# A change to a kernel

A Trainium2 kernel in raw Bass. Each change is traced through the code before it is run; then its result is given, and at the end why.

## The inputs

From the reference program:

~~~python
kernel_name = 'mk_gps_d1_gnn_r32_6d92fe'
~~~

The reference program's inputs, by name, type and shape:

~~~text
x: float32 [625, 1024]
src: int32 [10000]
dst: int32 [10000]
L0_gnn_W: float32 [4, 1024, 256]
L0_gnn_a_l: float32 [4, 256]
L0_gnn_a_r: float32 [4, 256]
L0_mix_w_qkv: float32 [1024, 3072]
L0_mix_w_o: float32 [1024, 1024]
L0_ffn_weight: float32 [1024, 1024]
L0_ffn_bias: float32 [1024]
~~~

## The kernel

This version passes the check below. Parts that the changes do not touch are left out, as marked.

~~~python
import concourse.bass as bass
from concourse import mybir
from contextlib import ExitStack
def gps_layer(nc, x, edges, a_lr, weights, ffn_weights, bias, out):
    f32, f32r, bf16 = mybir.dt.float32, mybir.dt.float32r, mybir.dt.bfloat16
    f16, i16, i32, fp8 = mybir.dt.float16, mybir.dt.int16, mybir.dt.int32, mybir.dt.float8e4
    ALU, ACT = mybir.AluOpType, mybir.ActivationFunctionType
    AX = mybir.AxisListType
    ds = bass.ds
    N, D = x.shape
    P = 125
    NT = N // P
    KT = D // 128
    HEADS, F = 4, 256
    CH = 512
    DK, PAIR = 64, 128
    NPAIR = D // PAIR
    HP = NPAIR // 2
    E = edges.shape[1]
    ET = E // P
    SEG = ET // NT
    RING = SEG // 2
    STATS_AT = [0, 1, 2, 3, 5, 6, 6, 7, 7]
    QUAD = 4
    HALF = (N + 1) // 2 + 1
    NPAD = 2 * ((N + 1) // 2)
    BASE = 4096
    GROUP_SEGS = [(0, 1), (2, 3), (4,)]
    NG = len(GROUP_SEGS)
    assert max(len(g) for g in GROUP_SEGS) * SEG * P < BASE and NT * P == N and ET * P == E
    MAGIC = 12582912.0
    NEG = -1.0e38
    NEG_FLOOR = -4.0e37
    SLOPE, LN_EPS, DEN_EPS = 0.2, 1e-5, 1e-6
    Z_CH, KV_CH, Q_CH = 2, 4, 2
    RQ = (Z_CH + KV_CH) * KT
    UPS = 2 * NT
    NU = D // CH * KT
    ctx = ExitStack()
    with ctx:
        base = (nc.sbuf_base + 31) // 32 * 32
        AREA = 60480
        RAW, WHI, WLO = 126016, 134208, 142400
        KVO, CNT, MSK, ELB, GAT = 150592, 154752, 161024, 167296, 172320
        PHI, TERN, TMP, FRAW, IOTA, END = 174752, 184992, 193184, 203424, 207520, 208800
        ctx.enter_context(nc.sbuf_tensor("arena", [128, END], mybir.dt.uint8))
        def at(name, shape, dtype, offset):
            return nc.alloc_sbuf_tensor_at(name, shape, dtype, offset=base + offset)
        def sb(name, shape, dtype=f32):
            return ctx.enter_context(nc.sbuf_tensor(name, shape, dtype))
# ... lines 51 to 53 left out
        z_hi = at("z_hi", [P, NT, D], f32r, AREA)
        z_lo = at("z_lo", [P, NT, D], f32r, AREA + 20480)
# ... lines 56 to 61 left out
        alr = at("alr", [P, 2, D], f32, AREA + 48512)
# ... lines 63 to 76 left out
        el_rows = at("el_rows", [P, 2, N], f32, ELB)
        q_t = at("q_t", [128, NPAIR, N], f32, CNT)
        packed = at("packed", [P, NG, NT, HALF], f32, GAT)
        score = at("score", [P, 2, N], f32, GAT)
        exp_a = at("exp_a", [P, N], f32, GAT + 5024)
        exp_b = at("exp_b", [P, N], f32, GAT + 7552)
        prob = at("prob", [P, 2, N], f32, GAT + 10080)
        pt_hi = at("pt_hi", [P, NT, P], f32r, GAT + 15104)
        pt_lo = at("pt_lo", [P, NT, P], f32r, GAT + 17632)
        diag = at("diag", [P, 2, NT, P], f32, GAT + 10080)
        junk = at("junk", [P, F], f32, GAT)
        centred = at("centred", [P, NT, D], f32, RAW)
        phi_q = at("phi_q", [P, NT, CH], f32, PHI)
        f_raw = at("f_raw", [128, 2, CH], f32, FRAW)
        above = at("above", [128, 2, CH], fp8, IOTA)
        bias_sb = at("bias_sb", [P, D], f32, PHI)
        quant_t = at("quant_t", [128, 2, KT, 128], bf16, PHI + 4096)
        tmp = at("tmp", [P, NT, CH], f32, TMP)
        unpack = at("unpack", [P, NT, HALF], f32, TMP)
        rows = at("rows", [P, 2, D], f32, TMP)
        iota = at("iota", [P, NPAD], f16, IOTA)
        ident = sb("ident", [128, 128])
        ones = sb("ones", [128, 128])
# ... lines 100 to 103 left out
        elr = sb("elr", [P, NT, 2 * HEADS])
        sm = sb("sm", [P, UPS, 6])
        ssum = sb("ssum", [P, UPS])
        rsum = sb("rsum", [P, UPS])
        den = sb("den", [P, 2, 2 * NPAIR])
        amax = sb("amax", [P, NT + 1])
        gmax = sb("gmax", [1, 1])
        abs_sum = sb("abs_sum", [128, NU + 1])
        scales = sb("scales", [128, 8])
        ps = ctx.enter_context(nc.psum_tensor("ps", [128, 8, 512], f32))
        pt_ps = ps[:, 5:7, :].rearrange("p b (c q) -> p (b c) q", q=128)
        AGG = 7
        def sem(name):
            return ctx.enter_context(nc.semaphore(name))
        edges_in, alr_in, bias_in = sem("edges_in"), sem("alr_in"), sem("bias_in")
        row_t_in = sem("row_t_in")
        x_in = [sem(f"x_in{t}") for t in range(NT)]
        raw_in = [sem(f"raw_in{s}") for s in range(QUAD)]
        f_in = [sem(f"f_in{s}") for s in range(2)]
        consts = sem("consts")
# ... lines 124 to 128 left out
        ln_a, ln_std = sem("ln_a"), sem("ln_std")
        row_mid, row_ready, row_t = sem("row_mid"), sem("row_ready"), sem("row_t")
        act_ready = sem("act_ready")
        up = sem("up")
        w_hi_ready, w_ready = sem("w_hi_ready"), sem("w_ready")
        w_used = sem("w_used")
        proj_done = sem("proj_done")
        z_hi_ready, z_used = sem("z_hi_ready"), sem("z_used")
        el = sem("el")
        el_ps, el_free = sem("el_ps"), sem("el_free")
        st = sem("st")
        exps = sem("exps")
        pr = sem("pr")
        pt_done, pt_hi_ready, pt_ready = sem("pt_done"), sem("pt_hi_ready"), sem("pt_ready")
        agg_done, agg_free = sem("agg_done"), sem("agg_free")
        rs = sem("rs")
        kq_copy, kq_min, kq_exp, kq_ready = sem("kq_copy"), sem("kq_min"), sem("kq_exp"), sem("kq_ready")
        ones_v, kv_done, kv_free = sem("ones_v"), sem("kv_done"), sem("kv_free")
        qt_done, qt_free = sem("qt_done"), sem("qt_free")
        f_abs, fscale, fs_ps = sem("f_abs"), sem("fscale"), sem("fs_ps")
        f_above, f_tern = sem("f_above"), sem("f_tern")
        num_done, at_v, attn_ready = sem("num_done"), sem("at_v"), sem("attn_ready")
        attn_t, attn_hi, attn_lo = sem("attn_t"), sem("attn_hi"), sem("attn_lo")
        wo_done, x1, centred_in = sem("wo_done"), sem("x1"), sem("centred_in")
        gm, gm_ps = sem("gm"), sem("gm_ps")
        quant, quant_ps, quant_ready = sem("quant"), sem("quant_ps"), sem("quant_ready")
        biased, ffn_done, y_ready, stored = sem("biased"), sem("ffn_done"), sem("y_ready"), sem("stored")
        X1S = 14
        LNS = 10
        ELS = 4
        EL0 = 1 + Z_CH * NT * ELS
        QT_STEP = 2 * KT - NT
        TERN_FIRST = 6
        NUNIT = HEADS * NT
        UNIT_STEPS = [5, 6, 7, 9, 10, 11, 12, 13, 14, 15]
        EL_STEP = 3
        def unit(u):
            return u // NT, u % NT
        def stream_q(i):
            return RQ + i if i < QUAD else RQ + QUAD + 2 * (i - QUAD) + 1
        def stream_o(i):
            return RQ + QUAD + 2 * i if i < NU - QUAD else RQ + NU + i
        NSTREAM = RQ + 2 * NU
        EARLY = RQ + QUAD
        block = ctx.enter_context(nc.Block())
        @block.sync
        def _(sp):
            sp.dma_start(edge_i[:], edges.rearrange("a (p t) -> p a t", p=P)).then_inc(edges_in, 16)
            for t in range(NT):
                sp.dma_start(x_sb[:, t, :], x[t * P:(t + 1) * P, :]).then_inc(x_in[t], 16)
            for s in range(QUAD):
                sp.dma_start(w_raw[:, s, :], weights[s]).then_inc(raw_in[s], 16)
            sp.dma_start(alr[:], bass.AP(a_lr.tensor, 0, [[0, P], [1, 2 * D]])).then_inc(alr_in, 16)
            def load_quad(q):
                for s in range(QUAD):
                    sp.wait_ge(w_ready, q * QUAD + (s + 1 - QUAD))
                    sp.dma_start(w_raw[:, s, :], weights[ds(q * QUAD + s, 1)].rearrange("a p n -> p (a n)"))\
                      .then_inc(raw_in[s], 16)
            for s in range(2):
                sp.dma_start(f_raw[:, s, :], ffn_weights[s]).then_inc(f_in[s], 16)
            with sp.Fori(1, NU // 2) as h:
                for s in range(2):
                    sp.wait_ge(f_abs, h * 2 + (s - 1))
                    sp.dma_start(f_raw[:, s, :], ffn_weights[ds(h * 2 + s, 1)].rearrange("a p n -> p (a n)"))\
                      .then_inc(f_in[s], 16)
            for s in range(2):
                sp.wait_ge(f_abs, NU + s - 1)
                sp.dma_start(f_raw[:, s, :], ffn_weights[s]).then_inc(f_in[s], 16)
            QA = EARLY // QUAD + 1
            with sp.Fori(1, QA) as q:
                load_quad(q)
            with sp.Fori(QA, NSTREAM // QUAD) as q:
                load_quad(q)
                for s in range(2):
                    u = (q - QA) * 2 + (s + 2)
                    sp.wait_ge(f_tern, u - 1)
                    sp.dma_start(f_raw[:, s, :], ffn_weights[ds(u, 1)].rearrange("a p n -> p (a n)"))\
                      .then_inc(f_in[s], 16)
            for u in range(2 + 2 * (NSTREAM // QUAD - QA), NU):
                sp.wait_ge(f_tern, u - 1)
                sp.dma_start(f_raw[:, u % 2, :], ffn_weights[u]).then_inc(f_in[u % 2], 16)
            sp.wait_ge(qt_done, 2 * NT)
            sp.dma_start(bias_sb[:], bass.AP(bias.tensor, 0, [[0, P], [1, D]])).then_inc(bias_in, 16)
            for t in range(NT):
                for c in range(2):
                    sp.wait_ge(y_ready, 2 * t + c + 1)
                    sp.dma_start(out[t * P:(t + 1) * P, c * CH:(c + 1) * CH],
                                 x_sb[:, t, c * CH:(c + 1) * CH]).then_inc(stored, 16)
            sp.wait_ge(stored, 16 * 2 * NT)
        @block.gpsimd
        def _(pool):
            pool.iota(iota[:], [[1, NPAD]], base=0, channel_multiplier=0,
                      allow_small_or_imprecise_dtypes=True).then_inc(consts, 1)
            pool.memset(zeros[:], 0.0).then_inc(consts, 1)
            pool.memset(ones[:], 1.0).then_inc(consts, 1)
            pool.memset(ident[:], 0.0).then_inc(consts, 1)
            pool.wait_ge(consts, 4)
            pool.affine_select(out=ident[:], in_=ident[:], compare_op=ALU.not_equal, fill=1.0, base=0,
                               pattern=[[-1, 128]], channel_multiplier=1).then_inc(consts, 1)
            pool.memset(kv_blocks[:], 0.0).then_inc(kv_zero, 1)
            def lo_quad(q):
                for s in range(QUAD):
                    pool.wait_ge(w_hi_ready, q * QUAD + (s + 1))
                    pool.tensor_tensor(w_lo[:, s, :], w_raw[:, s, :], w_hi[:, s, :].bitcast(f32),
                                       ALU.subtract).then_inc(w_ready, 1)
            lo_quad(0)
            for t in range(NT):
                for b in range(2):
                    pool.wait_ge(row_t_in, 2 * t + b + 1)
                    sl = (slice(None), slice(4 * b, 4 * b + 4), slice(t * P, (t + 1) * P))
                    pool.tensor_tensor(act_lo[sl], row_t_sb[:, b, :, :], act_hi[sl].bitcast(f32),
                                       ALU.subtract).then_inc(act_ready, 1)
            with pool.Fori(1, EARLY // QUAD) as q:
                lo_quad(q)
            def lo_q(i):
                pool.wait_ge(w_hi_ready, stream_q(i) + 1)
                pool.tensor_tensor(w_lo[:, i % QUAD, :], w_raw[:, stream_q(i) % QUAD, :],
                                   w_hi[:, i % QUAD, :].bitcast(f32), ALU.subtract).then_inc(w_ready, 1)
            def lo_o(i):
                c, k = i // KT, i % KT
                pool.wait_ge(w_hi_ready, stream_o(i) + 1)
                pool.tensor_tensor(wo_lo[:, k, c * CH:(c + 1) * CH], w_raw[:, stream_o(i) % QUAD, :],
                                   wo_hi[:, k, c * CH:(c + 1) * CH].bitcast(f32),
                                   ALU.subtract).then_inc(w_ready, 1)
# ... lines 253 to 261 left out
        def _(act):
            def hi_unit(slot):
                act.activation(w_hi[:, slot, :], w_raw[:, slot, :], ACT.Copy).then_inc(w_hi_ready, 1)
            def row(t):
                act.wait_ge(ln_a, LNS * t + 5)
                act.activation(ln[:, t, 1:2], ln[:, t, 0:1], ACT.Sqrt).then_inc(ln_std, 1)
                if t >= 2:
                    act.wait_ge(row_t, 2 * (t - 1))
                act.activation(rows[:, t % 2, :], x_sb[:, t, :], ACT.Identity, bias=ln[:, t, 7:8]).then_inc(row_mid, 1)
                act.wait_ge(row_mid, t + 1)
                act.wait_ge(ln_a, LNS * (t + 1))
                act.activation(rows[:, t % 2, :], rows[:, t % 2, :], ACT.Identity, scale=ln[:, t, 6:7])\
                   .then_inc(row_ready, 1)
            def split_rows(t):
                for b in range(2):
                    src = pt_ps[:, 4 * b:4 * b + 4, :P]
                    act.wait_ge(row_t, 2 * t + b + 1)
                    act.activation(act_hi[:, 4 * b:4 * b + 4, t * P:(t + 1) * P], src, ACT.Copy)
                    if t >= 1:
                        act.wait_ge(act_ready, 2 * (t - 1) + b + 1)
                    act.activation(row_t_sb[:, b, :, :], src, ACT.Copy).then_inc(row_t_in, 1)
            def copy_counts(g):
                for nt in range(NT):
                    act.wait_ge(count_done, g * NT + nt + 1)
                    act.activation(packed[:, g, nt, :], ps[:P, nt, :HALF], ACT.Copy).then_inc(bank_free, 1)
            def abs_of(pair):
                for u in (2 * pair, 2 * pair + 1):
                    act.wait_ge(f_in[u % 2], 16 * (u // 2 + 1))
                    act.activation(f_raw[:, u % 2, :], f_raw[:, u % 2, :], ACT.Abs,
                                   accum_out=abs_sum[:, u:u + 1]).then_inc(f_abs, 1)
            row(0)
            for s in range(QUAD):
# ... lines 294 to 307 left out
            copy_counts(2)
            def step_split(ci, k, q):
                s = k % QUAD
                act.wait_ge(raw_in[s], q * 16 + 16)
                if k < KT - 1:
                    act.wait_ge(w_used, ci * (KT - 1) + (k + 1))
                else:
                    act.wait_ge(proj_done, ci * NT + NT)
                hi_unit(s)
            with act.Fori(0, Z_CH) as c:
                for k in range(KT - 1):
                    step_split(c, k, c * 2 + (k // QUAD + 1))
                for nt in range(NT):
                    act.wait_ge(proj_done, c * NT + (nt + 1))
                    act.wait_ge(z_used, c * NT + (nt + 1))
                    act.activation(tmp[:, nt, :], ps[:P, nt, :], ACT.Copy).then_inc(bank_free, 1)
                step_split(c, KT - 1, c * 2 + 2)
                for nt in range(NT):
                    act.wait_ge(bank_free, (c + NG) * NT + (nt + 1))
                    act.activation(z_hi[:, nt, ds(c * CH, CH)], tmp[:, nt, :], ACT.Copy).then_inc(z_hi_ready, 1)
            def phi(dst, ci, round_, between=None):
                def exp(nt):
                    act.wait_ge(kq_min, round_ * NT + (nt + 1))
                    act.activation(dst[:, nt, :], dst[:, nt, :], ACT.Exp).then_inc(kq_exp, 1)
                for nt in range(NT):
                    act.wait_ge(proj_done, ci * NT + (nt + 1))
                    act.wait_ge(kq_ready, round_ * NT + (nt + 1))
                    act.activation(tmp[:, nt, :], ps[:P, nt, :], ACT.Copy).then_inc(bank_free, 1)
                    if nt >= 1:
                        exp(nt - 1)
                if between:
                    between()
                exp(NT - 1)
            def exps_of(u, un):
                b = u % 2
                act.wait_ge(st, un * 6 + 6)
                act.wait_ge(pr, un * 2 + 1)
                act.activation(exp_a[:], score[:, b, :], ACT.Exp, bias=sm[:, u, 2:3]).then_inc(exps, 1)
                act.activation(exp_b[:], score[:, b, :], ACT.Exp, bias=sm[:, u, 3:4], scale=SLOPE).then_inc(exps, 1)
            with act.Fori(0, 2) as j:
                for g in range(2 * KT):
                    if g == EL_STEP + 1:
                        for a in range(2):
                            act.wait_ge(el_ps, j * 2 + (a + 1))
                            act.activation(el_rows[:, a, :].rearrange("p (c q) -> p c q", q=P),
                                           pt_ps[:P, 0:NT, :P], ACT.Copy).then_inc(el_free, 1)
                        exps_of(0, j * UPS)
                    if g in UNIT_STEPS:
                        u = UNIT_STEPS.index(g)
                        act.wait_ge(pt_done, j * UPS + (u + 1))
                        act.wait_ge(agg_done, j * UPS + (u + 1))
                        act.activation(pt_hi[:], pt_ps[:P, 0:NT, :P], ACT.Copy).then_inc(pt_hi_ready, 1)
                        if u + 1 < UPS:
                            exps_of(u + 1, j * UPS + (u + 1))
                    def split():
                        ci = j * 2 + (Z_CH + g // KT)
                        step_split(ci, g % KT, ci * 2 + (g % KT // QUAD + 1))
                    if g == KT - 1:
                        phi(k_sb, j * 2 + Z_CH, j, split)
                    elif g == 2 * KT - 1:
                        for nt in range(NT):
                            act.wait_ge(proj_done, (j * 2 + (Z_CH + 1)) * NT + (nt + 1))
                            act.wait_ge(ones_v, 1)
                            act.wait_ge(kv_done, j * 2 + 1)
                            act.activation(v_sb[:, nt, :, 0:PAIR],
                                           ps[:P, nt, :].rearrange("p (r f) -> p r f", f=PAIR),
                                           ACT.Copy).then_inc(bank_free, 1)
                        split()
                    else:
                        split()
            def hi_at(dst, pos):
                act.wait_ge(raw_in[pos % QUAD], 16 * (pos // QUAD + 1))
                act.activation(dst, w_raw[:, pos % QUAD, :], ACT.Copy).then_inc(w_hi_ready, 1)
            def hi_q(i):
                ci, k = Z_CH + KV_CH + i // KT, i % KT
                if i + QUAD < NU:
                    if k < KT - 1:
                        act.wait_ge(w_used, ci * (KT - 1) + k + 1)
                    else:
                        act.wait_ge(proj_done, ci * NT + NT)
                    hi_at(w_hi[:, i % QUAD, :], stream_q(i + QUAD))
            def copy_q_t(i):
                c, t = i // NT, i % NT
                act.wait_ge(qt_done, i + 1)
                act.activation(q_t[:, HP * c:HP * c + HP, t * P:(t + 1) * P],
                               pt_ps[:, 4 * (i % 2):4 * (i % 2) + 4, :P], ACT.Copy).then_inc(qt_free, 1)
            act.wait_ge(agg_done, NUNIT + 1)
            act.wait_ge(kv_done, 2 * 2 + 1)
            for i in range(NU):
                ci = Z_CH + KV_CH + i // KT
                hi_at(wo_hi[:, i % KT, i // KT * CH:(i // KT + 1) * CH], stream_o(i))
                if i % KT == KT - 1:
                    phi(phi_q, ci, 2 + i // KT, lambda: hi_q(i))
                else:
                    hi_q(i)
                if i >= QT_STEP:
                    copy_q_t(i - QT_STEP)
            for i in range(NT, 2 * NT):
                copy_q_t(i)
            def second_ln(t):
                act.wait_ge(x1, X1S * t + 7)
                act.activation(centred[:, t, :], x_sb[:, t, :], ACT.Identity, bias=ln[:, t, 7:8]).then_inc(centred_in, 1)
                act.activation(ln[:, t, 1:2], ln[:, t, 0:1], ACT.Sqrt).then_inc(ln_std, 1)
            for t in range(NT):
                for b in range(2):
                    act.wait_ge(attn_t, 2 * t + b + 1)
                    act.activation(act_hi[:, 4 * b:4 * b + 4, t * P:(t + 1) * P],
                                   ps[:, 4 + b, :].rearrange("p (c q) -> p c q", q=128)[:, :, :P],
                                   ACT.Copy).then_inc(attn_hi, 1)
                if t >= 1:
                    second_ln(t - 1)
            second_ln(NT - 1)
            for t in range(NT):
                for b in range(2):
# ... lines 422 to 424 left out
                    act.activation(quant_t[:, t % 2, 4 * b:4 * b + 4, :P],
                                   ps[:, 6 + b, :].rearrange("p (c q) -> p c q", q=128)[:, :, :P],
                                   ACT.Copy, bias=-MAGIC).then_inc(quant_ready, 1)
        @block.vector
        def _(dve):
            def rstd_step(i, c, signal, n):
# ... lines 431 to 434 left out
                elif i == 1:
                    dve.tensor_tensor(c[:, 3:4], c[:, 2:3], c[:, 2:3], ALU.mult).then_inc(signal, 1)
                elif i == 2:
                    dve.tensor_tensor(c[:, 4:5], c[:, 3:4], c[:, 0:1], ALU.mult).then_inc(signal, 1)
                elif i == 3:
                    dve.tensor_scalar(c[:, 5:6], c[:, 4:5], -0.5, 1.5, ALU.mult, ALU.add).then_inc(signal, 1)
# ... lines 441 to 451 left out
            def onehots(n, s):
                dve.wait_ge(oh_used, n * SEG + (s + 1))
                dve.tensor_scalar(onehot_dst[:, s % RING, :], iota[:], dst_f[:, ds(n * SEG + s, 1)], None,
                                  ALU.is_equal).then_inc(oh_ready, 1)
                dve.tensor_scalar(onehot_src[:, s % RING, :], iota[:, :HALF], src_half[:, ds(n * SEG + s, 1)],
                                  src_worth[:, ds(n * SEG + s, 1)], ALU.is_equal, ALU.mult).then_inc(oh_ready, 1)
# ... lines 458 to 475 left out
            def segment(n, rows_at):
                for s in range(SEG):
                    steps = [(t, i) for t, first in rows_at for i, at_ in enumerate(STATS_AT) if first + at_ == s]
                    for t, step in steps:
                        if step == 2:
                            dve.wait_ge(ln_a, t * LNS + 2)
                    onehots(n, s)
                    for t, step in steps:
                        statistics(t, step)
# ... lines 485 to 487 left out
            segment(NT - 1, [])
            dve.wait_ge(f_abs, NU)
            dve.reduce_sum(abs_sum[:, NU:NU + 1], abs_sum[:, :NU], axis=AX.X).then_inc(fscale, 1)
            dve.wait_ge(row_t, 2 * NT)
            ups = 0
            dve.wait_ge(bank_free, NG * NT)
            for g in range(NG):
                pk, un, cs = packed[:, g, :, :], unpack[:], csum[:]
                dve.tensor_scalar(un, pk, -BASE / 2.0 + 48.0, 1.0 / BASE, ALU.add, ALU.mult).then_inc(up, 1)
                ups += 1
                dve.wait_ge(up, ups)
                dve.tensor_scalar(un, un, MAGIC, MAGIC, ALU.add, ALU.subtract).then_inc(up, 1)
                ups += 1
                dve.wait_ge(up, ups)
                dve.scalar_tensor_tensor(pk, un, -float(BASE), pk, ALU.mult, ALU.add).then_inc(up, 1)
                if g == 0:
                    dve.tensor_copy(cs, un).then_inc(up, 1)
# ... lines 505 to 516 left out
                              packed[:, NG - 1, :, :NPAD // 2], ALU.add).then_inc(up, 1)
            ups += 1
            dve.wait_ge(up, ups)
            dve.tensor_scalar(no_edge[:], counts[:], 0.0, NEG, ALU.is_equal, ALU.mult).then_inc(up, 1)
            ups += 1
            dve.wait_ge(up, ups)
            dve.sem_inc(z_used, NT)
            dve.wait_ge(alr_in, 16)
            dve.sem_inc(el, 1)
            with dve.Fori(0, Z_CH) as c:
                for nt in range(NT):
                    for a in range(2):
                        for side in range(2):
                            if a == 0 and side == 0:
                                dve.wait_ge(bank_free, (c + NG) * NT + (nt + 1))
                            dve.wait_ge(el, (c * NT + nt) * ELS + (2 * a + side + 1))
                            dve.scalar_tensor_tensor(
                                out=junk[:], in0=tmp[:, nt, a * F:(a + 1) * F], scalar=1.0,
                                in1=alr[:, side, ds(c * CH + a * F, F)], op0=ALU.mult, op1=ALU.mult,
                                accum_out=elr[:, nt, ds(c * 2 + (side * HEADS + a), 1)]).then_inc(el, 1)
                    dve.wait_ge(el, (c * NT + nt) * ELS + (ELS + 1))
                    dve.wait_ge(z_hi_ready, c * NT + (nt + 1))
                    dve.tensor_tensor(z_lo[:, nt, ds(c * CH, CH)], tmp[:, nt, :],
                                      z_hi[:, nt, ds(c * CH, CH)].bitcast(f32), ALU.subtract).then_inc(z_used, 1)
            dve.wait_ge(z_used, (1 + Z_CH) * NT)
            dve.wait_ge(fs_ps, 1)
            dve.tensor_scalar(scales[:, 0:1], ps[:, 7, 0:1], 1.0 / (D * D), None, ALU.mult).then_inc(fscale, 1)
            dve.wait_ge(fscale, 2)
            dve.tensor_scalar(scales[:, 1:2], scales[:, 0:1], 0.5, None, ALU.mult).then_inc(fscale, 1)
            dve.tensor_scalar(scales[:, 2:3], scales[:, 0:1], -0.5, None, ALU.mult).then_inc(fscale, 1)
            dve.wait_ge(fscale, 4)
            dve.sem_inc(kq_ready, NT)
            dve.memset(v_sb[:, :, :, PAIR:PAIR + 1], 1.0).then_inc(ones_v, 1)
            dve.sem_inc(pr, 1)
            def phi(dst, round_, ci):
                def end(nt):
                    dve.wait_ge(kq_exp, round_ * NT + (nt + 1))
                    dve.scalar_tensor_tensor(dst[:, nt, :], tmp[:, nt, :], 1.0, dst[:, nt, :],
                                             ALU.add, ALU.max).then_inc(kq_ready, 1)
                for nt in range(NT):
                    dve.wait_ge(bank_free, (ci + NG) * NT + (nt + 1))
                    dve.tensor_scalar(dst[:, nt, :], tmp[:, nt, :], 0.0, None, ALU.min).then_inc(kq_min, 1)
                    if nt >= 1:
                        end(nt - 1)
                end(NT - 1)
            def scores(u, j):
                a, dt = unit(u)
                un = j * UPS + u
                er = sm[:, u, 5:6]
                s0 = un * 6
                dve.tensor_scalar(er, elr[:, dt, ds(j * 2 + (HEADS + a), 1)], 0.0, None, ALU.add).then_inc(st, 1)
                dve.tensor_tensor_reduce(
                    out=score[:, u % 2, :], in0=no_edge[:, dt, :N],
                    in1=el_rows[:, a, :], scale=1.0, scalar=2 * NEG,
                    op0=ALU.add, op1=ALU.max, accum_out=sm[:, u, 0:1]).then_inc(st, 1)
                dve.wait_ge(st, s0 + 2)
                dve.tensor_scalar(sm[:, u, 1:2], sm[:, u, 0:1], er, NEG_FLOOR, ALU.add, ALU.max).then_inc(st, 1)
                dve.wait_ge(st, s0 + 3)
                dve.scalar_tensor_tensor(sm[:, u, 4:5], sm[:, u, 1:2], SLOPE, sm[:, u, 1:2],
                                         ALU.mult, ALU.max).then_inc(st, 1)
                dve.wait_ge(st, s0 + 4)
                dve.tensor_tensor(sm[:, u, 2:3], er, sm[:, u, 4:5], ALU.subtract).then_inc(st, 1)
                dve.scalar_tensor_tensor(sm[:, u, 3:4], er, SLOPE, sm[:, u, 4:5],
                                         ALU.mult, ALU.subtract).then_inc(st, 1)
            def probs(u, j):
                a, dt = unit(u)
                un = j * UPS + u
                dve.wait_ge(exps, un * 2 + 2)
                dve.tensor_tensor(exp_a[:], exp_a[:], exp_b[:], ALU.max).then_inc(pr, 1)
                dve.wait_ge(pr, un * 2 + 2)
                dve.tensor_tensor_reduce(out=prob[:, u % 2, :], in0=exp_a[:], in1=counts[:, dt, :N], scale=1.0,
                                         scalar=0.0, op0=ALU.mult, op1=ALU.add,
                                         accum_out=ssum[:, u:u + 1]).then_inc(pr, 1)
            def take(u, j):
                un = j * UPS + u
                dve.wait_ge(pt_hi_ready, un + 1)
                dve.tensor_tensor(pt_lo[:], pt_ps[:P, 0:NT, :P], pt_hi[:].bitcast(f32),
                                  ALU.subtract).then_inc(pt_ready, 1)
            def add_gat(u, j):
                a, dt = unit(u)
                un = j * UPS + u
                dve.tensor_scalar(rsum[:, u:u + 1], ssum[:, u:u + 1], 1e-30, None, ALU.max).then_inc(rs, 1)
                dve.wait_ge(rs, un * 2 + 1)
                dve.reciprocal(rsum[:, u:u + 1], rsum[:, u:u + 1]).then_inc(rs, 1)
                dve.wait_ge(rs, un * 2 + 2)
                dve.wait_ge(agg_done, un + 2)
                cols = ds(j * 2 * F + a * F, F)
                dve.scalar_tensor_tensor(x_sb[:, dt, cols], ps[:P, AGG, :F], rsum[:, u:u + 1],
                                         x_sb[:, dt, cols], ALU.mult, ALU.add).then_inc(agg_free, 1)
            with dve.Fori(0, 2) as j:
                for a in range(2):
                    for s in range(NT):
                        if a == 0 and s == 0:
                            dve.wait_ge(pr, j * (2 * UPS) + 1)
                        dve.tensor_scalar(diag[:, a, s, :], ident[:P, :P], elr[:, s, ds(j * 2 + a, 1)], None,
                                          ALU.mult).then_inc(el, 1)
                dve.wait_ge(up, ups)
                dve.wait_ge(el_free, j * 2 + 2)
                scores(0, j)
                probs(0, j)
                for u in range(UPS):
                    if UNIT_STEPS[u] == KT + 1:
                        phi(k_sb, j, j * 2 + Z_CH)
                    if u + 1 < UPS:
                        scores(u + 1, j)
                    take(u, j)
                    if u + 1 < UPS:
                        probs(u + 1, j)
                    add_gat(u, j)
                for b in range(2):
                    dve.wait_ge(kv_done, j * 2 + (b + 2))
                    dve.wait_ge(kv_zero, 1)
                    for h in range(2):
                        rws = slice(h * DK, (h + 1) * DK)
                        src = ps[rws, 5 + b, :2 * (PAIR + 1)].rearrange("p (r f) -> p r f", f=PAIR + 1)
                        dst = kv_blocks[rws, ds(j * HP + 2 * b, 2), :]
                        dve.tensor_copy(dst[:, :, h * DK:(h + 1) * DK], src[:, :, h * DK:(h + 1) * DK]).then_inc(kv_free, 1)
                        dve.tensor_copy(dst[:, :, PAIR + h:PAIR + h + 1], src[:, :, PAIR:PAIR + 1]).then_inc(kv_free, 1)
            def ternary(u):
                b, c, k = u % 2, u // KT, u % KT
                dve.wait_ge(f_in[b], 16 * ((NU + u) // 2 + 1))
                if u >= 2:
                    dve.wait_ge(f_tern, u - 1)
                dve.tensor_scalar(above[:, b, :], f_raw[:, b, :], scales[:, 1:2], None, ALU.is_gt,
                                  saturate=False).then_inc(f_above, 1)
                dve.wait_ge(f_above, u + 1)
                dve.scalar_tensor_tensor(tern[:, k, c * CH:(c + 1) * CH], f_raw[:, b, :], scales[:, 2:3],
                                         above[:, b, :], ALU.is_lt, ALU.subtract,
                                         saturate=False).then_inc(f_tern, 1)
            for u in range(TERN_FIRST):
                ternary(u)
# ... lines 648 to 651 left out
            PB = [3, 3, 2]
            def attention(t):
                for b, n in enumerate(PB):
                    dve.wait_ge(num_done, 3 * t + b + 1)
                    src = ps[:P, 5 + b, :n * (PAIR + 2)].rearrange("p (r f) -> p r f", f=PAIR + 2)
                    dve.tensor_scalar(den[:, t % 2, 6 * b:6 * b + 2 * n].rearrange("p (r h) -> p r h", h=2),
                                      src[:, :, PAIR:PAIR + 2], DEN_EPS, None, ALU.add).then_inc(at_v, 1)
                dve.wait_ge(at_v, 4 * t + 3)
                dve.reciprocal(den[:, t % 2, :], den[:, t % 2, :]).then_inc(at_v, 1)
# ... lines 661 to 670 left out
            def attn_split(t):
                for b in range(2):
                    dve.wait_ge(attn_hi, 2 * t + b + 1)
                    sl = (slice(None), slice(4 * b, 4 * b + 4), slice(t * P, (t + 1) * P))
                    dve.tensor_tensor(act_lo[sl], ps[:, 4 + b, :].rearrange("p (c q) -> p c q", q=128)[:, :, :P],
                                      act_hi[sl].bitcast(f32), ALU.subtract).then_inc(attn_lo, 1)
# ... lines 677 to 719 left out
            def quantise(t):
                dve.tensor_scalar(rows[:, t % 2, :], centred[:, t, :], ln[:, t, 5:6], 127.0,
                                  ALU.mult, ALU.min).then_inc(quant, 1)
                dve.wait_ge(quant, 3 + 2 * t + 1)
                dve.tensor_scalar(rows[:, t % 2, :], rows[:, t % 2, :], -128.0, MAGIC, ALU.max, ALU.add).then_inc(quant, 1)
            def finish(t):
                dve.wait_ge(biased, t + 1)
                for c in range(2):
                    dve.wait_ge(ffn_done, 2 * t + c + 1)
                    dve.scalar_tensor_tensor(x_sb[:, t, c * CH:(c + 1) * CH], ps[:P, 2 * (t % 2) + c, :],
                                             scales[:P, 5:6], x_sb[:, t, c * CH:(c + 1) * CH],
                                             ALU.mult, ALU.add).then_inc(y_ready, 1)
# ... lines 732 to 739 left out
        def _(pe):
            def three_pass(dst, a, b, first, last):
                pe.matmul(dst, a[0], b[0], start=first, stop=False)
                pe.matmul(dst, a[0], b[1], start=False, stop=False)
                return pe.matmul(dst, a[1], b[0], start=False, stop=last)
            def row_transposes(n):
                pe.wait_ge(row_ready, n + 1)
                for b in range(2):
                    if n > 0:
                        pe.wait_ge(row_t_in, 2 * (n - 1) + b + 1)
                    for c in range(4):
                        last = pe.transpose(pt_ps[:, 4 * b + c, :P],
                                            rows[:, n % 2, (4 * b + c) * 128:(4 * b + c + 1) * 128], ident[:P, :P])
                    last.then_inc(row_t, 1)
            def count(half, end):
                with pe.Fori(half, end) as q:
                    for s in range(RING):
                        pe.wait_ge(oh_ready, q * (2 * RING) + (2 * s + 2))
                        for nt in range(NT):
                            last = pe.matmul(ps[:P, nt, :HALF], onehot_dst[:, s, nt * P:(nt + 1) * P],
                                             onehot_src[:, s, :], start=False, stop=False)
                        last.then_inc(oh_used, 1)
            pe.sem_inc(oh_used, RING)
            pe.wait_ge(consts, 5)
            for g, segs in enumerate(GROUP_SEGS):
# ... lines 765 to 768 left out
                for n in segs:
# ... lines 770 to 777 left out
                    if n == segs[-1]:
                        for nt in range(NT):
                            pe.matmul(ps[:P, nt, :HALF], zeros[:], iota[:, :HALF], start=False,
                                      stop=True).then_inc(count_done, 1)
            pe.wait_ge(act_ready, 2 * NT)
            def step(ci, k, unit_no, slot):
                pe.wait_ge(w_ready, unit_no)
                for nt in range(NT):
                    if k == 0:
                        pe.wait_ge(bank_free, (ci + NG - 1) * NT + (nt + 1))
                    rws = slice(nt * P, (nt + 1) * P)
                    last = three_pass(ps[:P, nt, :], (act_hi[:, k, rws], act_lo[:, k, rws]),
                                      (w_hi[:, slot, :], w_lo[:, slot, :]), k == 0, k == KT - 1)
                    if k == KT - 1:
                        last.then_inc(proj_done, 1)
                if k < KT - 1:
                    last.then_inc(w_used, 1)
            with pe.Fori(0, Z_CH) as c:
                for k in range(KT):
                    step(c, k, c * KT + (k + 1), k % QUAD)
            pe.wait_ge(fscale, 1)
            pe.matmul(ps[:, 7, 0:1], ones[:], abs_sum[:, NU:NU + 1], start=True, stop=True).then_inc(fs_ps, 1)
            pe.sem_inc(kv_done, 1)
            pe.sem_inc(agg_done, 1)
            pe.sem_inc(agg_free, 1)
            pe.sem_inc(kv_free, 1)
            with pe.Fori(0, 2) as j:
                for g in range(2 * KT):
                    u = UNIT_STEPS.index(g) if g in UNIT_STEPS else None
                    if u is not None:
                        a, dt = unit(u)
                        un = j * UPS + u
                        pe.wait_ge(pr, un * 2 + 3)
                        for s in range(NT):
                            last = pe.transpose(pt_ps[:P, s, :P], prob[:, u % 2, s * P:(s + 1) * P], ident[:P, :P])
                        last.then_inc(pt_done, 1)
                    ci = j * 2 + (Z_CH + g // KT)
                    step(ci, g % KT, ci * KT + (g % KT + 1), g % QUAD)
                    if g == EL_STEP:
                        for a in range(2):
                            pe.wait_ge(el, j * (2 * NT) + (EL0 + a * NT + NT))
                            if a == 1:
                                pe.wait_ge(el_free, j * 2 + 1)
                            else:
                                pe.wait_ge(kv_free, j * 8 + 1)
                            for s in range(NT):
                                last = pe.matmul(pt_ps[:P, s, :P], ones[:P, :P], diag[:, a, s, :], start=True, stop=True)
                            last.then_inc(el_ps, 1)
                    if u is not None:
                        pe.wait_ge(pt_ready, un + 1)
                        pe.wait_ge(agg_free, un + 1)
                        cols = ds(j * 2 * F + a * F, F)
                        for s in range(NT):
                            last = three_pass(ps[:P, AGG, :F], (pt_hi[:, s, :], pt_lo[:, s, :]),
                                              (z_hi[:, s, cols], z_lo[:, s, cols]), s == 0, s == NT - 1)
                        last.then_inc(agg_done, 1)
                pe.wait_ge(bank_free, (j * 2 + (Z_CH + 1 + NG)) * NT + NT)
                pe.wait_ge(kq_ready, j * NT + 2 * NT)
                for b in range(2):
                    for r in range(2):
                        pr_ = 2 * b + r
                        for nt in range(NT):
                            last = pe.matmul(ps[:, 5 + b, r * (PAIR + 1):(r + 1) * (PAIR + 1)],
                                             k_sb[:, nt, pr_ * PAIR:(pr_ + 1) * PAIR], v_sb[:, nt, pr_, :],
                                             start=nt == 0, stop=nt == NT - 1)
                    last.then_inc(kv_done, 1)
            def q_transposes(i):
                pe.wait_ge(kq_ready, 3 * NT + i + 1)
                if i >= 2:
                    pe.wait_ge(qt_free, i - 1)
                for r in range(HP):
                    last = pe.transpose(pt_ps[:, 4 * (i % 2) + r, :P], phi_q[:, i % NT, r * 128:(r + 1) * 128],
                                        ident[:P, :P])
                last.then_inc(qt_done, 1)
            for i in range(NU):
                if i == QT_STEP:
                    pe.wait_ge(kv_free, 2 * 8 + 1)
                if i >= QT_STEP:
                    q_transposes(i - QT_STEP)
# ... lines 857 to 859 left out
            def numerator(t):
                for r in range(NPAIR):
                    b, i = r // 3, r % 3
                    last = pe.matmul(ps[:P, 5 + b, i * (PAIR + 2):(i + 1) * (PAIR + 2)],
                                     q_t[:, r, t * P:(t + 1) * P], kv_blocks[:, r, :], start=True, stop=True)
                    if i == 2 or r == NPAIR - 1:
                        last.then_inc(num_done, 1)
            def attn_transposes(t):
                for b in range(2):
                    pe.wait_ge(attn_ready, 6 * (t + 1))
                    for c in range(4):
                        last = pe.transpose(ps[:, 4 + b, c * 128:c * 128 + P],
                                            rows[:, t % 2, (4 * b + c) * 128:(4 * b + c + 1) * 128], ident[:P, :P])
                    last.then_inc(attn_t, 1)
# ... lines 874 to 898 left out
            def quant_transposes(t):
                pe.wait_ge(quant, 3 + 2 * (t + 1))
                for b in range(2):
                    if t > 0:
                        pe.wait_ge(quant_ready, 2 * (t - 1) + b + 1)
                    for c in range(4):
                        last = pe.transpose(ps[:, 6 + b, c * 128:c * 128 + P],
                                            rows[:, t % 2, (4 * b + c) * 128:(4 * b + c + 1) * 128], ident[:P, :P])
                    last.then_inc(quant_ps, 1)
# ... lines 908 to 920 left out
def _units(w):
    rows, cols = w.shape
    return w.reshape(rows // 128, 128, cols // 512, 512).transpose(2, 0, 1, 3).reshape(-1, 128, 512)
# ... lines 924 to 943 left out
def kernel(x, src, dst, L0_gnn_W, L0_gnn_a_l, L0_gnn_a_r, L0_mix_w_qkv, L0_mix_w_o, L0_ffn_weight, L0_ffn_bias):
# ... lines 945 to 953 left out
    args = [nc.dram_tensor(k, v.shape, mybir.dt.from_np(v.dtype), kind="ExternalInput").ap()
            for k, v in arrays.items()]
    out = nc.dram_tensor("out_0", x.shape, mybir.dt.float32, kind="ExternalOutput").ap()
# ... lines 957 to 960 left out
~~~

## The check

Each version is built for the chip and then run in the instruction-level simulator with its race detector on. The run must end, and the outputs must be finite and agree with the reference within bounds. A version can fail by a data race, a semaphore race, a deadlock, NaN or inf, wrong values, a read of memory that it has not written, or a refusal by the build. The simulator fills memory that was never written with NaN and refuses most reads of bytes that still belong to an earlier tile.

## Change 1, to the kernel above

~~~diff
--- before.py
+++ after.py
@@ -83,7 +83,7 @@
         prob = at("prob", [P, 2, N], f32, GAT + 10080)
         pt_hi = at("pt_hi", [P, NT, P], f32r, GAT + 15104)
         pt_lo = at("pt_lo", [P, NT, P], f32r, GAT + 17632)
-        diag = at("diag", [P, 2, NT, P], f32, GAT + 10080)
+        diag = at("diag", [P, 2, NT, P], f32, FRAW)
         junk = at("junk", [P, F], f32, GAT)
         centred = at("centred", [P, NT, D], f32, RAW)
         phi_q = at("phi_q", [P, NT, CH], f32, PHI)
@@ -111,7 +111,7 @@
         abs_sum = sb("abs_sum", [128, NU + 1])
         scales = sb("scales", [128, 8])
         ps = ctx.enter_context(nc.psum_tensor("ps", [128, 8, 512], f32))
-        pt_ps = ps[:, 5:7, :].rearrange("p b (c q) -> p (b c) q", q=128)
+        pt_ps = ps[:, 5:8, :].rearrange("p b (c q) -> p (b c) q", q=128)
         AGG = 7
         def sem(name):
             return ctx.enter_context(nc.semaphore(name))
@@ -135,6 +135,7 @@
         proj_done = sem("proj_done")
         z_hi_ready, z_used = sem("z_hi_ready"), sem("z_used")
         el = sem("el")
+        diag_ready = sem("diag_ready")
         el_ps, el_free = sem("el_ps"), sem("el_free")
         st = sem("st")
         exps = sem("exps")
@@ -156,12 +157,11 @@
         X1S = 14
         LNS = 10
         ELS = 4
-        EL0 = 1 + Z_CH * NT * ELS
         QT_STEP = 2 * KT - NT
         TERN_FIRST = 6
         NUNIT = HEADS * NT
         UNIT_STEPS = [5, 6, 7, 9, 10, 11, 12, 13, 14, 15]
-        EL_STEP = 3
+        EL_STEP = 2
         def unit(u):
             return u // NT, u % NT
         def stream_q(i):
@@ -192,7 +192,7 @@
                     sp.dma_start(f_raw[:, s, :], ffn_weights[ds(h * 2 + s, 1)].rearrange("a p n -> p (a n)"))\
                       .then_inc(f_in[s], 16)
             for s in range(2):
-                sp.wait_ge(f_abs, NU + s - 1)
+                sp.wait_ge(el_ps, 2 * 2)
                 sp.dma_start(f_raw[:, s, :], ffn_weights[s]).then_inc(f_in[s], 16)
             QA = EARLY // QUAD + 1
             with sp.Fori(1, QA) as q:
@@ -325,7 +325,7 @@
                 for nt in range(NT):
                     act.wait_ge(bank_free, (c + NG) * NT + (nt + 1))
                     act.activation(z_hi[:, nt, ds(c * CH, CH)], tmp[:, nt, :], ACT.Copy).then_inc(z_hi_ready, 1)
-            def phi(dst, ci, round_, between=None):
+            def phi(dst, ci, round_, between, interleaved=False):
                 def exp(nt):
                     act.wait_ge(kq_min, round_ * NT + (nt + 1))
                     act.activation(dst[:, nt, :], dst[:, nt, :], ACT.Exp).then_inc(kq_exp, 1)
@@ -333,11 +333,11 @@
                     act.wait_ge(proj_done, ci * NT + (nt + 1))
                     act.wait_ge(kq_ready, round_ * NT + (nt + 1))
                     act.activation(tmp[:, nt, :], ps[:P, nt, :], ACT.Copy).then_inc(bank_free, 1)
-                    if nt >= 1:
+                    if nt >= 1 and interleaved:
                         exp(nt - 1)
-                if between:
-                    between()
-                exp(NT - 1)
+                between()
+                for nt in range(NT - 1 if interleaved else 0, NT):
+                    exp(nt)
             def exps_of(u, un):
                 b = u % 2
                 act.wait_ge(st, un * 6 + 6)
@@ -350,7 +350,7 @@
                         for a in range(2):
                             act.wait_ge(el_ps, j * 2 + (a + 1))
                             act.activation(el_rows[:, a, :].rearrange("p (c q) -> p c q", q=P),
-                                           pt_ps[:P, 0:NT, :P], ACT.Copy).then_inc(el_free, 1)
+                                           pt_ps[:P, a * NT:(a + 1) * NT, :P], ACT.Copy).then_inc(el_free, 1)
                         exps_of(0, j * UPS)
                     if g in UNIT_STEPS:
                         u = UNIT_STEPS.index(g)
@@ -397,7 +397,7 @@
                 ci = Z_CH + KV_CH + i // KT
                 hi_at(wo_hi[:, i % KT, i // KT * CH:(i // KT + 1) * CH], stream_o(i))
                 if i % KT == KT - 1:
-                    phi(phi_q, ci, 2 + i // KT, lambda: hi_q(i))
+                    phi(phi_q, ci, 2 + i // KT, lambda: hi_q(i), i == NU - 1)
                 else:
                     hi_q(i)
                 if i >= QT_STEP:
@@ -523,28 +523,40 @@
             dve.sem_inc(z_used, NT)
             dve.wait_ge(alr_in, 16)
             dve.sem_inc(el, 1)
-            with dve.Fori(0, Z_CH) as c:
+            def take_z(c):
                 for nt in range(NT):
                     for a in range(2):
                         for side in range(2):
                             if a == 0 and side == 0:
                                 dve.wait_ge(bank_free, (c + NG) * NT + (nt + 1))
                             dve.wait_ge(el, (c * NT + nt) * ELS + (2 * a + side + 1))
+                            col = side * HEADS + 2 * c + a
                             dve.scalar_tensor_tensor(
                                 out=junk[:], in0=tmp[:, nt, a * F:(a + 1) * F], scalar=1.0,
-                                in1=alr[:, side, ds(c * CH + a * F, F)], op0=ALU.mult, op1=ALU.mult,
-                                accum_out=elr[:, nt, ds(c * 2 + (side * HEADS + a), 1)]).then_inc(el, 1)
+                                in1=alr[:, side, c * CH + a * F:c * CH + (a + 1) * F], op0=ALU.mult, op1=ALU.mult,
+                                accum_out=elr[:, nt, col:col + 1]).then_inc(el, 1)
                     dve.wait_ge(el, (c * NT + nt) * ELS + (ELS + 1))
                     dve.wait_ge(z_hi_ready, c * NT + (nt + 1))
-                    dve.tensor_tensor(z_lo[:, nt, ds(c * CH, CH)], tmp[:, nt, :],
-                                      z_hi[:, nt, ds(c * CH, CH)].bitcast(f32), ALU.subtract).then_inc(z_used, 1)
-            dve.wait_ge(z_used, (1 + Z_CH) * NT)
+                    dve.tensor_tensor(z_lo[:, nt, c * CH:(c + 1) * CH], tmp[:, nt, :],
+                                      z_hi[:, nt, c * CH:(c + 1) * CH].bitcast(f32), ALU.subtract).then_inc(z_used, 1)
+            def diagonals(j):
+                for a in range(2):
+                    if j > 0:
+                        dve.wait_ge(el_ps, a + 1)
+                    for s in range(NT):
+                        dve.tensor_scalar(diag[:, a, s, :], ident[:P, :P], elr[:, s, 2 * j + a:2 * j + a + 1], None,
+                                          ALU.mult).then_inc(diag_ready, 1)
+            take_z(0)
             dve.wait_ge(fs_ps, 1)
             dve.tensor_scalar(scales[:, 0:1], ps[:, 7, 0:1], 1.0 / (D * D), None, ALU.mult).then_inc(fscale, 1)
+            diagonals(0)
             dve.wait_ge(fscale, 2)
             dve.tensor_scalar(scales[:, 1:2], scales[:, 0:1], 0.5, None, ALU.mult).then_inc(fscale, 1)
             dve.tensor_scalar(scales[:, 2:3], scales[:, 0:1], -0.5, None, ALU.mult).then_inc(fscale, 1)
             dve.wait_ge(fscale, 4)
+            take_z(1)
+            dve.wait_ge(z_used, (1 + Z_CH) * NT)
+            diagonals(1)
             dve.sem_inc(kq_ready, NT)
             dve.memset(v_sb[:, :, :, PAIR:PAIR + 1], 1.0).then_inc(ones_v, 1)
             dve.sem_inc(pr, 1)
@@ -604,22 +616,17 @@
                 dve.scalar_tensor_tensor(x_sb[:, dt, cols], ps[:P, AGG, :F], rsum[:, u:u + 1],
                                          x_sb[:, dt, cols], ALU.mult, ALU.add).then_inc(agg_free, 1)
             with dve.Fori(0, 2) as j:
-                for a in range(2):
-                    for s in range(NT):
-                        if a == 0 and s == 0:
-                            dve.wait_ge(pr, j * (2 * UPS) + 1)
-                        dve.tensor_scalar(diag[:, a, s, :], ident[:P, :P], elr[:, s, ds(j * 2 + a, 1)], None,
-                                          ALU.mult).then_inc(el, 1)
                 dve.wait_ge(up, ups)
                 dve.wait_ge(el_free, j * 2 + 2)
                 scores(0, j)
+                scores(1, j)
                 probs(0, j)
                 for u in range(UPS):
                     if UNIT_STEPS[u] == KT + 1:
                         phi(k_sb, j, j * 2 + Z_CH)
-                    if u + 1 < UPS:
-                        scores(u + 1, j)
                     take(u, j)
+                    if u + 2 < UPS:
+                        scores(u + 2, j)
                     if u + 1 < UPS:
                         probs(u + 1, j)
                     add_gat(u, j)
@@ -792,11 +799,11 @@
                         last.then_inc(proj_done, 1)
                 if k < KT - 1:
                     last.then_inc(w_used, 1)
+            pe.wait_ge(fscale, 1)
+            pe.matmul(ps[:, 7, 0:1], ones[:], abs_sum[:, NU:NU + 1], start=True, stop=True).then_inc(fs_ps, 1)
             with pe.Fori(0, Z_CH) as c:
                 for k in range(KT):
                     step(c, k, c * KT + (k + 1), k % QUAD)
-            pe.wait_ge(fscale, 1)
-            pe.matmul(ps[:, 7, 0:1], ones[:], abs_sum[:, NU:NU + 1], start=True, stop=True).then_inc(fs_ps, 1)
             pe.sem_inc(kv_done, 1)
             pe.sem_inc(agg_done, 1)
             pe.sem_inc(agg_free, 1)
@@ -815,13 +822,15 @@
                     step(ci, g % KT, ci * KT + (g % KT + 1), g % QUAD)
                     if g == EL_STEP:
                         for a in range(2):
-                            pe.wait_ge(el, j * (2 * NT) + (EL0 + a * NT + NT))
-                            if a == 1:
-                                pe.wait_ge(el_free, j * 2 + 1)
+                            pe.wait_ge(diag_ready, j * (2 * NT) + (a * NT + NT))
+                            if a == 0:
+                                pe.wait_ge(kv_free, j * 8 + 1)
                             else:
-                                pe.wait_ge(kv_free, j * 8 + 1)
+                                pe.wait_ge(agg_free, j * UPS + 1)
+                                pe.wait_ge(fscale, 2)
                             for s in range(NT):
-                                last = pe.matmul(pt_ps[:P, s, :P], ones[:P, :P], diag[:, a, s, :], start=True, stop=True)
+                                last = pe.matmul(pt_ps[:P, a * NT + s, :P], ones[:P, :P], diag[:, a, s, :],
+                                                 start=True, stop=True)
                             last.then_inc(el_ps, 1)
                     if u is not None:
                         pe.wait_ge(pt_ready, un + 1)
~~~

### Trace

1. Hunks in order.
 - `diag` moves from GAT+10080 to FRAW (5000 bytes per partition: 2·5·125·4).
 - `pt_ps` widens from banks 5–6 to 5–7 (12 slots of 128 columns).
 - New semaphore `diag_ready`; `EL0` removed; `EL_STEP` 3 to 2.
 - SP: the reload of `f_raw` slots 0 and 1 waits `el_ps` ≥ 4 instead of `f_abs`.
 - ACT `phi`: the exps come after all copies unless `interleaved`; `el_rows` is read from slots `a*NT..`.
 - DVE: `take_z` unrolled, `diagonals(0)` after `take_z(0)`, `diagonals(1)` after `take_z(1)`; `scores` runs two units ahead, after `take(u)`.
 - PE: the scale matmul into bank 7 moves before the Z loop; the EL step uses `diag_ready`, `agg_free`, `fscale`.

2. Bytes of `diag`. FRAW = 203424, and 5000 bytes end at 208424. `f_raw` is 4096 bytes to 207520 = IOTA; `iota` and `above` lie at IOTA..208800. `iota` is f16 with NPAD = 626 (N = 625), so 1252 bytes. `diag` covers 904 bytes of iota/above. Who reads `iota` last? DVE `onehots`, earlier on DVE, and PE `matmul(... zeros[:], iota[:, :HALF])`, ending in `count_done`. DVE passed `bank_free` ≥ NG·NT before the unpack, and ACT's `copy_counts` increments that after `count_done`. So iota's PE reads are over. The `onehots` reads finished too: PE consumed `oh_ready` before `count_done`.

3. `f_raw` before `diag`. The last accesses are ACT's Abs in place, `f_abs` to NU = 16, and DVE waits `f_abs, NU` before `reduce_sum`. DMA loads into it completed before the Abs. The prior second reload waited only `f_abs`; now it waits `el_ps` 4. `diag` is written by `diagonals(0)` on DVE after the `f_abs` wait, so ordered.

4. `above`, written by DVE in `ternary`, overlaps the tail of `diag` (a = 1, read by PE). `ternary` waits `f_in[b]` ≥ 16·((16+u)//2+1) = 144, which is the reload after `el_ps` ≥ 4. `el_ps` gains two per j, so 4 means both j's matmuls done. Closed by that wait.

5. Can the SP stall deadlock? SP issues `wait_ge(el_ps, 4)` before the `QA` weight streams. `load_quad(q)` for q ≥ 1 feeds `weights` units 4 and up. In program order, SP: first `f_raw` loads, Fori h, then the two reloads, then `with sp.Fori(1, QA) as q: load_quad(q)`. The reloads now wait on `el_ps` = 4, which PE reaches at j = 1, g = 2.

6. What must PE do first? `step(c, k, c*KT+(k+1), ...)` waits `w_ready` up to 16 for the Z loop, then 17.. for j = 0, g = 0. `w_ready` comes from `lo_quad` on Pool, which waits `w_hi_ready`; ACT's `step_split` waits `act.wait_ge(raw_in[s], q * 16 + 16)`, with q = 1 for the first four splits. So `raw_in[s]` ≥ 32 is needed, the second load of slot s, from `load_quad(1)`. Is there another loader of `w_raw`? The printed SP block has the prologue `sp.dma_start(w_raw[:, s, :], weights[s])` giving 16, and `load_quad` only. No other queue is printed loading `w_raw`; the SP block is printed whole.

7. Check with numbers. At c = 0, k = 0: q = 0·2 + (0//4 + 1) = 1, so the wait is `raw_in[0]` ≥ 32. SP is an in-order stream: its `wait_ge(el_ps, 4)` stands before `load_quad(1)`. PE in the Z loop has `w_ready` = 4 from `lo_quad(0)`; step k = 4 asks `w_ready` ≥ 5. Unit 5 needs `w_hi` slot 0 from ACT, needing raw unit 4. PE stops at c = 0, k = 4. `el_ps` stays 0, since its only increments are in the j loop after Z.

8. Could DMAs on SP skip a wait? The wait is on the issuing sequencer; the Trainium skill's DMA page says semaphore waits happen on the issuing sequencer before dispatch, and the instruction stream is sequential. Does any hidden line raise `el_ps` or load weights? Left-out lines 253–261 are at the end of Pool and the start of ACT's block; 294–307 are ACT's opening. A load there would be an addition to `raw_in` counts: the stated loads give quad q exactly 16·(q+1), matching `hi_at`'s `16 * (pos // QUAD + 1)`, so the counts leave no room for another. The cycle holds: SP waits for PE, PE for Pool, Pool for ACT, ACT for SP.

9. Does the moved scale matmul matter earlier? PE waits `fscale` ≥ 1 before Z; DVE's `reduce_sum` follows `f_abs` ≥ 16, and those loads precede the reload on SP, each needing only `f_abs`. ACT's `abs_of` calls sit partly in left-out lines, ahead of `copy_counts(2)` or near it. PE thus passes. Bank 7 is then read by DVE under `fs_ps`.

10. Remaining places. The j = 0 EL step: a = 1 uses slots 5..9, banks 6 and 7; `fscale` ≥ 2 covers DVE's bank 7 read; `agg_free` ≥ 1 is met by `sem_inc`. For j = 1 it asks `agg_free` ≥ 11, all ten `add_gat` done. `diag_ready` 5, 10, 15, 20 matches ten per `diagonals` call.
 `diagonals(1)` waits `el_ps` ≥ 1 and then ≥ 2 on DVE, before `dve.sem_inc(kq_ready, NT)`. PE at j = 0, g = 2 needs no `kq_ready`; ACT needs it only at g = KT-1 = 7. That ordering would be free of a cycle.
 `scores(u+2)` overwrites `score[u%2]` after `take(u)`, whose `pt_hi_ready` un+1 follows `exps_of(u)` on ACT. `sm` columns are per unit; ACT's overwrite of `el_rows` at j = 1 follows its `st` waits of j = 0 in `exps_of`.

11. `score`'s arithmetic of `st` counts stays six per unit in order, so `s0 + 2` is reached by DVE's own increments. `phi` with exps after `between()`: at g = 7, `split()` waits `proj_done`, which PE gives without needing the exps; DVE's `end(0)` waits `kq_exp` 1, which ACT later gives. No cycle there.

12. Weighing. Aliasing and PSUM suspicions close on named waits. The SP wait `sp.wait_ge(el_ps, 2 * 2)` stands ahead of every weight load past the first four units, while `el_ps` needs more than sixteen units projected. That holds on every schedule, and no access before it is found unordered. The forecast is a hang: SP at `el_ps`, ACT at `raw_in[0]` ≥ 32, PE at `w_ready` ≥ 5.

Verdict before the run: it deadlocks (chance of passing: 4 in 100).

### Result

The version deadlocked.

~~~text
DeadlockException: Deadlock detected!
simulate(): machine quiescent with 36 timeline(s) still parked — deadlock:
  core 0 I-138: parked on SemWait { wait: SyncWait { sync_type: semaphore, id: 137, ant_name: Some("el_ps"), wait_mode: sem_ge_imm, wait_value: Some(4), wait_reg: None }, receive_overhead_ns: 0 }
  core 0 I-1770: parked on SemWait { wait: SyncWait { sync_type: semaphore, id: 121, ant_name: Some("bank_free"), wait_mode: sem_ge_imm, wait_value: Some(16), wait_reg: None }, receive_overhead_ns: 11 }
  core 0 I-329: parked on SemWait { wait: SyncWait { sync_type: semaphore, id: 129, ant_name: Some("w_hi_ready"), wait_mode: sem_ge_reg, wait_value: None, wait_reg: Some("Pool_tmp_326") }, receive_overhead_ns: 35 }
  core 0 I-3543: parked on SemWait { wait: SyncWait { sync_type: semaphore, id: 130, ant_name: Some("w_ready"), wait_mode: sem_ge_reg, wait_value: None, wait_reg: Some("PE_tmp_3540") }, receive_overhead_ns: 29 }
[cut]
~~~

## Trying a fix

Step 7 found the cycle: I-138 is SP at `el_ps` 4 ahead of `load_quad(1)`, and I-1770's `bank_free` 16 is `take_z(0)` waiting behind it. The register waits print no value and the rest is cut. The reload belongs between the two `load_quad` loops.

~~~diff
--- before.py
+++ after.py
@@ -192,10 +192,10 @@
                     sp.dma_start(f_raw[:, s, :], ffn_weights[ds(h * 2 + s, 1)].rearrange("a p n -> p (a n)"))\
                       .then_inc(f_in[s], 16)
+            QA = EARLY // QUAD + 1
+            with sp.Fori(1, QA) as q:
+                load_quad(q)
             for s in range(2):
                 sp.wait_ge(el_ps, 2 * 2)
                 sp.dma_start(f_raw[:, s, :], ffn_weights[s]).then_inc(f_in[s], 16)
-            QA = EARLY // QUAD + 1
-            with sp.Fori(1, QA) as q:
-                load_quad(q)
             with sp.Fori(QA, NSTREAM // QUAD) as q:
                 load_quad(q)
~~~

Quads 1 to 13 carry units 4 to 55, enough for both rounds of the j loop, and their `w_ready` waits stop at 52, which needs no ternary. The reload then precedes units 2 onward of `f_raw`, so the `f_in` counts stand. The remaining risk is a fault hidden so far: the second EL group writes bank 6 while ACT may read slot 4 there, on other bytes, and the unprinted ternary lines may order work differently. Chance of passing: 83 in 100.

The patched version failed with a data race.

~~~text
PsumBankConflict: PSUM bank conflict (core 0): Activation READ(ps) and the earlier PE WRITE(ps) both use PSUM bank 6, partitions 0-31, and nothing orders them: the earlier instruction is PE instruction #764 and engine Activation is only synchronized with PE instructions through #761. Two engines may not access one 2048-byte PSUM bank within the same 32-partition quadrant at the same time, reads included and whether or not their bytes overlap (here partitions 0-124 on PE and 0-124 on Activation): the bank is one single-ported RAM per partition and the hardware does not arbitrate. On trn2 the NEFF runs to completion and NRT reports TRAINIUM_NC_ERROR_TYPE_PSUM_COLLISION (NRT_EXEC_COMPLETED_WITH_ERR, code 1004), a colliding read can return corrupted data and a colliding Activation or DVE write is mostly dropped; measured for every pairing of a PE write, an Activation read or write and a DVE read or write in one block, clean across quadrants and across banks. Order the two with a semaphore wait, or put them on different banks. (neuron-cc's scheduler fences such pairs, in a pass concourse 
~~~

### A second try, on top of the first

The run shows the first fault gone and another, which the deadlock hid, now met. PE and Activation use bank 6 unordered. Slots hold 128 columns, four to a bank: group a = 0 fills slots 0 to 4 of banks 5 and 6, group a = 1 fills 5 to 9 of banks 6 and 7. ACT's first `el_rows` copy reads slot 4 in bank 6 while PE may write slot 5 there, since change 1 dropped `el_free` from the second group. `agg_free` and `fscale` order only bank 7. PE has to wait for `el_free` at j * 2 + 1 before the second group. Moving that group wholly into bank 7 cannot serve, because five slots exceed its four. The opposite pairing, a first-group write under ACT's second read, is ordered by PE's queue and `el_ps`.

~~~diff
--- before.py
+++ after.py
@@ -827,4 +827,5 @@
                                 pe.wait_ge(kv_free, j * 8 + 1)
                             else:
+                                pe.wait_ge(el_free, j * 2 + 1)
                                 pe.wait_ge(agg_free, j * UPS + 1)
                                 pe.wait_ge(fscale, 2)
~~~

ACT copies the first group after `el_ps` j * 2 + 1, and its splits before that copy need only steps through g = 2, which PE has issued, so the wait closes no cycle. Counts 1 and 3 are ACT's first increments of each round. Later writes to banks 5 to 7 follow DVE's `el_free` and `pr` waits. What remains is a fault beyond this point, mainly in unprinted ternary lines. Chance of passing: 86 in 100.

The patched version passed the check.

The pass confirms both mends together; it was not run on a chip. The patch cures the collision and gives up the overlap of the second group's matmuls with ACT's first `el_rows` copy, so that group no longer needs slots of its own. "PE has to wait for `el_free`" is too strong: ACT could wait for `el_ps` at `j * 2 + 2` before its first read. No run tested the `el_free` wait without the moved reload.

## Why change 1 failed

Two rules decide the case. From the code and the first message: a wait on SP holds up every DMA that SP issues after it. Before the change, `sp.wait_ge(f_abs, NU + s - 1)` stood there, which ACT's Abs work satisfies without any Z result. The new wait needs 35 weight units; only its place was wrong, since it still guards `diag`.

From the second message and the Trainium skill's PSUM page: two engines that use one bank in the same 32-partition quadrant need an order even where their bytes differ. Before the change, PE's second group waited for `el_free` at `j * 2 + 1`, which kept it behind ACT's first read.

A chip would hang on the first fault too: the Trainium skill's DMA page puts semaphore waits on the issuing sequencer before dispatch. On the second, by the PSUM page, a chip does not stall: where the accesses meet it reports a collision, and the read can return wrong data. Not run on a chip.

The trace in hindsight. The forecast was right. Steps 5 to 8 decided it, and the first message bears them out: SP is parked with its value, and Pool and PE on the semaphores that steps 6 and 7 name for them. Their values are in registers, so PE's 5 is from the code.

Step 12 is false where it says "Aliasing and PSUM suspicions close on named waits". Step 10 named banks 6 and 7 for the second group and checked `fscale` and `agg_free`, but did not ask who still reads slot 4 of bank 6. The hang hid this until the first patch let the run go on, and the second run reported it.

Step 8 partly rested on left-out lines, inferring from counts that no other load exists. Step 9 has a slip that does not touch the verdict: it puts the `abs_of` calls "partly" in left-out lines, but no call is printed, so all of them are there.

To carry over. When a wait on a queue that issues DMAs is changed to a later event, list every load issued after it on that queue and check whether that event needs any of them. When a wait between two engines that use PSUM is dropped because their slots no longer overlap, compare their banks and 32-partition quadrants, not their bytes.
